# mLSTM block, routed experts, context mixing and gated feed-forward over tokens

A Trainium2 kernel in raw Bass, and a series of changes to it. Each change is traced through the code, then its result is given.

The kernel keeps the token activations `X` in SBUF as 16 tiles of 128 tokens and runs numbered stages over them, with one instruction stream per engine. Stage 1 is the mLSTM: `mlstm_tiles` loops over batches and four tiles per batch, and the Pool and Scalar engines prepare tile k + 1 before they finish tile k or k - 1. The later stages normalise `X` again, choose 4 of 16 experts per token, run the shared and routed experts on 256-row tiles, mix in a context product and end with a blocked feed-forward layer. Within a stage, engines are ordered by counting semaphores, many of which are waited on through `done(n, credit)`. Between stages, `stage_end` drains every engine and waits for all five, so that a later arena can reuse the bytes of an earlier one.

## The inputs

The reference program's inputs, by name, type and shape:

~~~text
x: float32 [4, 512, 512]
ctx_2048: float32 [4, 512, 512]
L0_xattn_Wi: float32 [1536, 16]
L0_xattn_bi: float32 [16]
L0_xattn_Wf: float32 [1536, 16]
L0_xattn_bf: float32 [16]
L0_xattn_ln_scale: float32 [512]
L0_ffn_router_w: float32 [16, 512]
L0_ffn_e_bias: float32 [16]
L0_ffn_gate_up_proj: float32 [16, 384, 512]
L0_ffn_down_proj: float32 [16, 512, 192]
L0_ffn_shared_gate_w: float32 [192, 512]
L0_ffn_shared_up_w: float32 [192, 512]
L0_ffn_shared_down_w: float32 [512, 192]
L1_ffn_w_gate: float32 [2048, 512]
L1_ffn_w_up: float32 [2048, 512]
L1_ffn_w_down: float32 [512, 2048]
~~~

## The kernel

This version passes the check below. Parts that the changes do not touch are left out, as marked.

~~~python
from contextlib import ExitStack, contextmanager
from itertools import chain
import concourse.bass as bass
from concourse import mybir
F32 = mybir.dt.float32
F32R = mybir.dt.float32r
BF16 = mybir.dt.bfloat16
I32 = mybir.dt.int32
U32 = mybir.dt.uint32
ALU = mybir.AluOpType
ACT = mybir.ActivationFunctionType
AX = mybir.AxisListType
P = 128
B, S, E = 4, 512, 512
NT = B * S // P
CPB = S // P
KC = E // P
NH, DH = 16, 32
HPG = P // DH
NG = NH // HPG
V1 = DH + 1
QSCALE = float(DH) ** -0.5
EPS_LN, EPS_H = 1e-5, 1e-6
NEG = -1e30
NE, TOPK, FI = 16, 4, 192
FH = FI // 2
MT = 256
SHARED_T = B * S // MT
ROUTED_T = (TOPK * B * S + NE * (MT - 1)) // MT
ETILES = SHARED_T + ROUTED_T
HALVES = 2 * ETILES
SHARED_ROWS = SHARED_T * MT
ROWS = ETILES * MT
ZROWS = (ROWS - SHARED_ROWS) // NT
ZP = ZROWS // 8
assert ZP * 8 * NT == ROWS - SHARED_ROWS and ZP <= P
HID = 2048
BLK = 256
NBLK = HID // BLK
HCB = BLK // P
XSCALE = float(S) ** -0.5
QK = 6
X_STEPS = 18
MLSTM_STEPS = 11
class Steps:
    def __init__(self, eng, sem):
        self.eng, self.sem, self.base, self.n = eng, sem, 0, 0
    def __call__(self, ins):
        ins.then_inc(self.sem, 1)
        self.n += 1
        self.eng.wait_ge(self.sem, self.base + self.n)
    def tell(self, ins):
        ins.then_inc(self.sem, 1)
        self.n += 1
    def before(self, k):
        self.eng.wait_ge(self.sem, self.base + self.n - k)
# ... lines 57 to 64 left out
def done(n, credit=2):
    return n + 1 + credit
class Arena:
    def __init__(self, nc, at):
        self.nc, self.at = nc, at
# ... lines 70 to 77 left out
def build(nc, x, ctx, ctxT, Wi, bi, Wf, bf, ln_scale, router_wT, e_bias, gate_upT, downT,
          w_gateT, w_upT, w_downT, out, stop=99):
    with ExitStack() as stack:
        def sem(name):
            return stack.enter_context(nc.semaphore(name))
        base = (nc.sbuf_base + 63) // 64 * 64
        keep = Arena(nc, base)
        X = keep("X", [P, NT, E])
        ident = keep("ident", [P, P])
        stats = keep("stats", [P, NT, 6])
        mv = keep("mv", [P, NT, 2])
        std = keep("std", [P, NT])
        rstd = keep("rstd", [P, NT])
        gain = keep("gain", [P, NT, NH])
        statsx = keep("statsx", [P, CPB, 6])
        mvx = keep("mvx", [P, CPB, 2])
        stdx = keep("stdx", [P, CPB])
        rstdx = keep("rstdx", [P, CPB])
        eps = keep("eps", [P, 2])
        slot = keep("slot", [P, NT, TOPK], U32)
        ck = keep("ck", [P, NT, TOPK])
        etab = keep("etab", [1, ETILES + 1], I32)
        pA, pB, pC, pD = [stack.enter_context(nc.psum_tensor(f"p{n}", [P, 2, 512], F32)) for n in "ABCD"]
        M_dram = nc.dram_tensor("M_dram", (P, S), F32, kind="Internal").ap()
        Xs = nc.dram_tensor("Xs", (ROWS, E), F32, kind="Internal").ap()
        Ys = nc.dram_tensor("Ys", (ROWS, E), F32, kind="Internal").ap()
# ... lines 104 to 117 left out
        IG = a1a("IG", [P, S])
        FG = a1a("FG", [P, S])
# ... lines 120 to 125 left out
        WQ = a1a("WQ", [P, S])
        WK = a1a("WK", [P, S])
        NR = a1a("NR", [P, S])
# ... lines 129 to 131 left out
        DG = a1a("DG", [P, CPB, P])
# ... lines 133 to 141 left out
        Cm = a1b("Cm", [P, 2, NH, P])
        St = a1b("St", [P, NH, V1])
        stm = a1b("stm", [P, NH, V1])
        h1 = a1b("h1", [P, NH, V1])
        sq = a1b("sq", [P, NH, DH])
        hsum = a1b("hsum", [P, NH])
        den = a1b("den", [P, NT, NH])
        vsum = a1b("vsum", [P, NT, NH])
        rec = a1b("rec", [P, NT, NH])
        a2 = Arena(nc, keep.at)
        xn2 = a2("xn2", [P, NT, E])
        xT2 = a2("xT2", [P, 2, KC, P])
        rw = a2("rw", [P, KC, NE])
        eb = a2("eb", [P, NE])
        sc = a2("sc", [P, NT, NE])
        sw = a2("sw", [P, NT, NE])
        eq = a2("eq", [P, NT, NE])
        oh = a2("oh", [P, TOPK, NT, NE])
        pr = a2("pr", [P, NT, NE])
        mx = a2("mx", [P, NT])
        ix = a2("ix", [P, NT])
        csum = a2("csum", [P, NT])
        crec = a2("crec", [P, NT])
        slf = a2("slf", [P, TOPK, NT])
        ckr = a2("ckr", [P, TOPK, NT])
        selb = a2("selb", [P, NT, NE], BF16)
        tri = a2("tri", [P, P], BF16)
        onesb = a2("onesb", [P, P], BF16)
        iotam = a2("iotam", [P, NE])
# ... lines 171 to 201 left out
        G = a4("G", [P, CPB, TOPK + 1, E])
# ... lines 203 to 258 left out
        k_hi_x, k_lo_x, v_hi_x, v_lo_x = [sem(n) for n in ("k_hi_x", "k_lo_x", "v_hi_x", "v_lo_x")]
        mvx_ready, stdx_ready, qf_ready, q_hi_x, q_lo_x = [sem(n) for n in ("mvx_ready", "stdx_ready", "qf_ready", "q_hi_x", "q_lo_x")]
        s_done, s_sig, s_hi_x, s_lo_x, o_done, o_added = [sem(n) for n in ("s_done", "s_sig", "s_hi_x", "s_lo_x", "o_done", "o_added")]
        xn4_ready, fT_done, f_hi_ready, f_lo_ready = [sem(n) for n in ("xn4_ready", "fT_done", "f_hi_ready", "f_lo_ready")]
        fw_loaded = [sem(f"fw_loaded{p}") for p in range(2)]
        fw_hi, fw_lo = sem("fw_hi"), sem("fw_lo")
        fgu, fsg_ready, fh_ready, fh_hi_ready, fh_lo_ready, fdn, fadd, next_stats = [
            sem(n) for n in ("fgu", "fsg_ready", "fh_ready", "fh_hi_ready", "fh_lo_ready", "fdn", "fadd", "next_stats")]
        out_written = sem("out_written")
        scaled_heads, mixed = sem("scaled_heads"), sem("mixed")
        ENGINES = 5
        def stage_end(eng, k):
            eng.drain().then_inc(stage_done[k], 1)
            eng.wait_ge(stage_done[k], ENGINES)
        def bc(ap, shape):
            while len(ap.shape) < len(shape):
                ap = ap.unsqueeze(len(ap.shape))
            return ap.to_broadcast(shape)
        def flat(ap):
            return ap.rearrange("p a b -> p (a b)")
        def heads(ap):
            return ap.rearrange("p (h d) -> p h d", h=NH)
        def heads_of(t):
            return qT[:, bass.ds(t, 1)].rearrange("p o k n -> p (o k n)").rearrange("p (h d) -> p h d", h=NH)
        def mlstm_tiles(loop):
            with loop(B - 1) as i:
                for k in range(1, CPB + 1):
                    yield i, k, True
            for k in range(1, CPB):
                yield B - 1, k, False
        def where(i, k):
            return CPB * i + k, i + k // CPB, k % CPB, k % 2, 48 * (2 * i + k // 2 + 1)
        E_LOOPS = (HALVES - 2) // 4 - 1
        S_LOOPS = 2 * SHARED_T // 4 - 1
        KEPT = 2 * S_LOOPS - 1
        def shared_steps(eng):
            with eng.Fori(0, S_LOOPS) as i:
                for k in range(1, 5):
                    yield i, k, True
        def routed_steps(eng):
            with eng.Fori(S_LOOPS, E_LOOPS) as i:
                for k in range(1, 5):
                    yield i, k, True
            for k in range(1, HALVES - 4 * E_LOOPS):
                yield E_LOOPS, k, False
        def both_steps(eng):
            yield from shared_steps(eng)
            yield from routed_steps(eng)
        def weights_loaded(i, m):
            skipped = 0 if isinstance(i, int) and 2 * i + m < 2 else S_LOOPS - m % 2
            return 32 * (i + m // 2 + 1 - skipped)
        def batch_steps(loop):
            with loop(B - 1) as b:
                yield b, True
            yield B - 1, False
        UNITS = NBLK * B
        F_LOOPS = (UNITS - B) // 8
        def ffn_first():
            for k in range(1, B):
                yield 0, k, True
        def ffn_steps(eng):
            with eng.Fori(0, F_LOOPS) as i:
                for k in range(B, B + 8):
                    yield i, k, True
            for k in range(B, UNITS - 8 * F_LOOPS):
                yield F_LOOPS, k, False
        def tbank(i):
            return (pC, pD)[i // 2][:, i % 2]
        block = stack.enter_context(nc.Block())
        @block.sync
        def _(sp):
            def store_X():
                for b in range(B):
                    sp.dma_start(out[b].rearrange("(i p) f -> p i f", p=P), X[:, CPB * b:CPB * (b + 1), :]).then_inc(out_written, 16)
                sp.wait_ge(out_written, 16 * B)
# ... lines 334 to 356 left out
                    zrow = sp.snap(t * ZROWS + SHARED_ROWS)
                    sp.wait_ge(qk_done, done(NG * (t - 2) + 3, QK))
                    sp.dma_start(kT[:, p], ctxT[bass.ds(b, 1), :, c * P:(c + 1) * P].rearrange("o (k p) s -> p (o k) s", p=P)).then_inc(tile_loaded[p], 16)
                    sp.dma_start(cx[:, p], ctx[bass.ds(b, 1), c * P:(c + 1) * P, :].rearrange("o p f -> p (o f)")).then_inc(tile_loaded[p], 16)
                    sp.dma_start(Mb[:, p], M_dram[bass.ds(b * 32, NH), c * P:(c + 1) * P].unsqueeze(0).to_broadcast([P, NH, P])).then_inc(tile_loaded[p], 16)
                    sp.dma_start(Xs[bass.ds(zrow, ZROWS), :].rearrange("(r p) f -> p r f", p=ZP),
                                 zero[0:ZP, :].unsqueeze(1).to_broadcast([ZP, 8, E])).then_inc(zero_filled, 16)
            sp.wait_ge(zero_filled, 16 * NT)
            stage_end(sp, 1)
            sp.dma_start(rw[:, :, :], router_wT.rearrange("(k p) e -> p k e", p=P)).then_inc(rout_loaded, 16)
            sp.dma_start(eb[:, :], e_bias.rearrange("(o f) -> o f", o=1).to_broadcast([P, NE])).then_inc(rout_loaded, 16)
            def load_rows(i, m):
                p, n = m % 2, 2 * i + m
                if not isinstance(i, int):
                    n = sp.snap(n)
                row, turned = n * MT, done(2 * n - 3, 3)
                sp.wait_ge(xT_e, turned)
                sp.sem_inc(sp_note, 1)
                sp.dma_start(xr[:, p], Xs[bass.ds(row, MT), :].rearrange("(q p) f -> p q f", p=P)).then_inc(xr_loaded[p], 16)
# ... lines 376 to 386 left out
            def store_half(i, k):
                u, q = 4 * i + k, k % 2
                sp.wait_ge(y_e, done(u))
                sp.dma_start(Ys[bass.ds(u * P, P), :], yo[:, q]).then_inc(ys_written[q], 16)
            load_weights(0, 0, e=0)
            load_weights(0, 1, e=0)
            sp.wait_ge(xn2_ready, NT)
            sp.dma_start(Xs[0:SHARED_ROWS, :].rearrange("(t p) f -> p t f", p=P), xn2[:, :, :]).then_inc(shared_stored, 16)
            sp.wait_ge(shared_stored, 16)
            for m in range(3):
# ... lines 397 to 403 left out
            for k in range(1, 5):
                if k == 2:
                    load_rows(S_LOOPS - 1, 3)
                if k == 4:
                    sp.wait_ge(etab_ready, 1)
                    load_weights(S_LOOPS - 1, 4)
                    sp.wait_ge(xs_written, 16 * NT * TOPK)
                    load_rows(S_LOOPS - 1, 4)
                store_half(S_LOOPS - 1, k - 1)
# ... lines 413 to 421 left out
            def load_k(b):
                sp.dma_start(cr[:, 0], ctx[bass.ds(b, 1)].rearrange("o (i p) f -> p (o i) f", p=P)).then_inc(k_loaded, 16)
            def load_v(b):
                sp.dma_start(cr[:, 1], ctxT[bass.ds(b, 1)].rearrange("o (k p) s -> p (o k) s", p=P)).then_inc(v_loaded, 16)
            def load_shared(b, i):
                sp.dma_start(G[:, i, TOPK, :], Ys[bass.ds((CPB * b + i) * P, P), :]).then_inc(gs_loaded[i], 16)
            for i in range(CPB):
                load_shared(0, i)
# ... lines 430 to 439 left out
            def load_block(i, p):
                blk = 2 * i + p
                sp.wait_ge(fw_hi, done(blk - 2))
                sp.wait_ge(fw_lo, done(blk - 2))
                for m, w in enumerate((w_gateT, w_upT, w_downT)):
                    sp.dma_start(w_raw[p][:, m], w[bass.ds(blk, 1)].rearrange("o p f -> p (o f)")).then_inc(fw_loaded[p], 16)
# ... lines 446 to 460 left out
        def _(pool):
# ... lines 462 to 489 left out
            def weighted_k(i, k):
                t, b, c, p, loads = where(i, k)
                if c < CPB - 1:
                    pool.wait_ge(tile_loaded[p], loads)
                    pool.wait_ge(qk_done, done(NG * (t - 2) + 3, QK))
                    pool.tensor_tensor(kw[:, p], heads(cx[:, p]), bc(tk[:, 1, c, bass.ds(b * 32, NH)], [P, NH, DH]),
                                       ALU.mult).then_inc(kw_ready, 1)
            def mask(i, k):
                t, b, c, p, loads = where(i, k)
                pool.wait_ge(arg_ready, done(t))
                pool.sem_inc(pool_note, 1)
                pool.affine_select(out=Dm[:, p], in_=Dm[:, p], compare_op=ALU.is_ge, fill=masked,
                                   base=0, pattern=[[0, NH], [1, P]], channel_multiplier=-1).then_inc(arg_masked, 1)
            def state(i, k):
                t, b, c, p, loads = where(i, k)
                if c < CPB - 1:
                    pool.wait_ge(inter_done, done(3 * b + c - 1))
                    if c > 0:
                        pool.tensor_tensor(St[:, :, :], St[:, :, :], bc(decB[:, c, bass.ds(b * 32, NH)], [P, NH, V1]),
                                           ALU.mult).then_inc(St_decayed, 1)
                        pool.wait_ge(St_decayed, 3 * b + c + 1)
                    pool.wait_ge(stm_ready, done(3 * b + c))
                    if c == 0:
                        pool.sem_inc(St_decayed, 1)
                        pool.tensor_copy(St[:, :, :], stm[:, :, :]).then_inc(St_ready, 1)
                    else:
                        pool.tensor_tensor(St[:, :, :], St[:, :, :], stm[:, :, :], ALU.add).then_inc(St_ready, 1)
            def scaled(i, k):
                t = CPB * i + k
                pool.wait_ge(sq_ready, done(t))
                pool.sem_inc(pool_note, 1)
                hc = heads_of(t)
                pool.tensor_tensor(hc, hc, heads(lnb[:, :]), ALU.mult).then_inc(hl_ready, 1)
            weighted_k(0, 0)
            mask(0, 0)
            weighted_k(0, 1)
            mask(0, 1)
            state(0, 0)
            for i, k, looped in mlstm_tiles(lambda n: pool.Fori(0, n)):
                more = looped or CPB * i + k + 1 < NT
                if more:
                    weighted_k(i, k + 1)
                    mask(i, k + 1)
                scaled(i, k - 1)
                state(i, k)
            scaled(0, NT - 1)
            stage_end(pool, 1)
            for g in range(1, B):
                gs = slice(CPB * g, CPB * (g + 1))
                pool.wait_ge(scaled_heads, g + 1)
                pool.wait_ge(mixed, g)
                pool.tensor_tensor(flat(X[:, gs, :]), flat(X[:, gs, :]), qT[:, gs].rearrange("p c k n -> p (c k n)"), ALU.add).then_inc(mixed, 1)
            pool.memset(onesb[:, :], 1.0)
            pool.memset(tri[:, :], 1.0)
            pool.memset(d0[:, :, :], 1.0)
            pool.memset(ton[:, :], 1.0)
            pool.iota(iota256[:, :], [[MT, 8]], base=0, channel_multiplier=0, allow_small_or_imprecise_dtypes=True)
            pool.iota(iotan[:, :], [[1, ETILES + 1]], base=0, channel_multiplier=0, allow_small_or_imprecise_dtypes=True)
            steps(pool.iota(iotam[:, :], [[1, NE]], base=-99, channel_multiplier=0, allow_small_or_imprecise_dtypes=True))
            pool.affine_select(out=tri[:, :], in_=tri[:, :], compare_op=ALU.is_gt, fill=0.0,
                               base=0, pattern=[[1, P]], channel_multiplier=-1)
# ... lines 551 to 553 left out
            def gu_split(i, m):
                p, n = m % 2, 2 * i + m
                pool.wait_ge(gw_hi, done(n))
                pool.tensor_tensor(gu_lo[:, p], gu_raw[:, p], gu_hi[:, p].bitcast(F32), ALU.subtract).then_inc(gw_lo, 1)
            def dn_split(i, m):
                p, n = m % 2, 2 * i + m
                pool.wait_ge(dw_hi, done(n))
                pool.tensor_tensor(dn_lo[:, p], dn_raw[:, p], dn_hi[:, p].bitcast(F32), ALU.subtract).then_inc(dw_lo, 1)
# ... lines 562 to 568 left out
            for t in range(NT):
                for k in range(TOPK):
                    pool.indirect_dma_start(out=Xs, out_offset=bass.IndirectOffsetOnAxis(ap=slot[:, t, k:k + 1], axis=0),
                                            in_=xn2[:, t, :], in_offset=None).then_inc(xs_written, 16)
            gu_split(S_LOOPS, 1)
            for i, k, looped in routed_steps(pool):
# ... lines 575 to 597 left out
            def w_split(i, m):
                p, blk = m % 2, 2 * i + m
                pool.wait_ge(fw_hi, done(blk))
                pool.tensor_tensor(w_lo[p][:, :, :], w_raw[p][:, :, :], w_hi[p][:, :, :].bitcast(F32), ALU.subtract).then_inc(fw_lo, 1)
# ... lines 602 to 605 left out
            def h_split(i, k):
                for j in range(HCB):
                    pool.wait_ge(fh_hi_ready, done(HCB * (8 * i + k) + j))
                    pool.tensor_tensor(fh_lo[:, k % 2, j], fh[:, j], fh_hi[:, k % 2, j].bitcast(F32), ALU.subtract).then_inc(fh_lo_ready, 1)
# ... lines 610 to 615 left out
        def _(act):
# ... lines 617 to 619 left out
            steps = Steps(act, act_step)
            def std_of(tiles):
                return act.activation(std[:, tiles], mv[:, tiles, 1], ACT.Sqrt, bias=eps[:, 0:1])
            act.wait_ge(consts_ready, 1)
            for b in range(B):
                act.wait_ge(mv_ready, b + 1)
                std_of(slice(CPB * b, CPB * (b + 1))).then_inc(std_ready, 1)
                for k in range(KC):
                    act.wait_ge(xT_done, KC * b + k + 1)
                    act.activation(qT[:, CPB * b:CPB * (b + 1), k], (pA, pB)[k // 2][:, k % 2].rearrange("p (i n) -> p i n", n=P), ACT.Copy).then_inc(xT_kept, 1)
            act.wait_ge(gates_kept, B)
            steps(act.activation(t1[:, :], FG[:, :], ACT.Abs))
            steps(act.activation(t2[:, :], t1[:, :], ACT.Exp, scale=-1.0))
            act.activation(t1[:, :], t2[:, :], ACT.Ln, bias=1.0).then_inc(lsig_ready, 1)
            act.wait_ge(aM_ready, 2)
            for c in range(CPB):
                cs = slice(c * P, (c + 1) * P)
                act.activation(WQ[:, cs], Mq[:, cs], ACT.Exp, bias=mprev[:, c:c + 1], scale=-1.0)
                act.activation(WK[:, cs], Aq[:, cs], ACT.Exp, bias=mneg[:, c:c + 1])
                act.activation(dec[:, c:c + 1], mprev[:, c:c + 1], ACT.Exp, bias=mneg[:, c:c + 1])
            act.activation(NR[:, :], t2[:, :], ACT.Exp, scale=-1.0).then_inc(exps_ready, 1)
            for q in range(4):
                act.wait_ge(tok_done, q + 1)
# ... lines 643 to 647 left out
            def prepare(i, k):
# ... lines 649 to 657 left out
                act.wait_ge(intra_done, done(t - 2))
                act.activation(v1[:, p, :, 0:DH], heads(cx[:, p]), ACT.Copy).then_inc(v1_ready, 1)
                act.wait_ge(arg_masked, done(t))
                act.activation(Dm[:, p], Dm[:, p], ACT.Exp).then_inc(D_ready, 1)
            def squares(i, k):
                t = CPB * i + k
                act.wait_ge(hc_ready, done(t))
                act.wait_ge(sq_used, done(t - 1))
                act.sem_inc(act_note, 1)
                act.activation(sq[:, :, :], heads_of(t), ACT.Square).then_inc(sq_ready, 1)
            prepare(0, 0)
            prepare(0, 1)
            for i, k, looped in mlstm_tiles(lambda n: act.Fori(0, n)):
                if looped or CPB * i + k + 1 < NT:
                    prepare(i, k + 1)
                squares(i, k - 1)
            squares(0, NT - 1)
            act.wait_ge(var_ready, 1)
            act.activation(flat(gain[:, :, :]), flat(vsum[:, :, :]), ACT.Sqrt).then_inc(std_h_ready, 1)
            stage_end(act, 1)
            for t in range(NT):
                if t % CPB == 0:
                    act.wait_ge(mv_ready, B + 1 + t // CPB)
                    std_of(slice(t, t + CPB)).then_inc(std_ready, 1)
                act.wait_ge(xT_done, KC * B + t + 1)
                if t >= 2:
                    act.wait_ge(sc_done, t - 1)
                act.activation(flat(xT2[:, t % 2]), pA[:, t % 2], ACT.Copy).then_inc(xT_kept, 1)
            def gu_split(i, m):
                p, n = m % 2, 2 * i + m
                act.wait_ge(ew_loaded[p], weights_loaded(i, m))
                act.wait_ge(gu_e, done(2 * n - 3, 3))
                act.activation(gu_hi[:, p], gu_raw[:, p], ACT.Copy).then_inc(gw_hi, 1)
            def dn_split(i, m):
                p, n = m % 2, 2 * i + m
                act.wait_ge(ew_loaded[p], weights_loaded(i, m))
                act.wait_ge(dn_e, done(2 * n - 3, 3))
                act.activation(dn_hi[:, p], dn_raw[:, p], ACT.Copy).then_inc(dw_hi, 1)
            def x_split(i, k):
                u, q = 4 * i + k, k % 2
                act.wait_ge(xT_e, done(u, 3))
                act.wait_ge(gu_e, done(u - 2, 3))
                act.activation(flat(x_hi[:, q]), pA[:, q], ACT.Copy).then_inc(x_hi_e, 1)
            def silu(i, k):
                u, q = 4 * i + k, k % 2
                act.wait_ge(gu_e, done(u, 3))
                act.wait_ge(hh_e, done(u - 2))
                act.activation(sg[:, q], pB[:, q, 0:FI], ACT.Silu).then_inc(sg_e, 1)
            def h_split(i, k):
                u, q = 4 * i + k, k % 2
                act.wait_ge(hT_e, done(u))
                act.wait_ge(dn_e, done(u - 2, 3))
                act.activation(flat(h_hi[:, q]), pC[0:FH, q, 0:2 * P], ACT.Copy).then_inc(h_hi_e, 1)
            def y_keep(i, k):
                u, q = 4 * i + k, k % 2
                act.wait_ge(dn_e, done(u, 3))
                act.wait_ge(ys_written[q], 16 * (2 * i + k // 2 + 1))
                act.activation(yo[:, q], pD[:, q], ACT.Copy).then_inc(y_e, 1)
            def step(i, k, looped):
                h_split(i, k - 1)
                if looped or 4 * i + k + 1 < HALVES:
                    x_split(i, k + 1)
            def step_end(i, k):
                silu(i, k)
                y_keep(i, k - 1)
            act.wait_ge(sc_done, NT)
            act.activation(flat(sc[:, :, :]), pC[:, 0, 0:NT * NE], ACT.Sigmoid).then_inc(sc_ready, 1)
            for m in range(2):
                gu_split(0, m)
                dn_split(0, m)
            for s in (gw_hi, dw_hi):
                act.wait_ge(s, done(1))
                act.sem_inc(s, KEPT)
            x_split(0, 0)
            x_split(0, 1)
            silu(0, 0)
            for i, k, looped in shared_steps(act):
                step(i, k, looped)
                step_end(i, k)
            gu_split(S_LOOPS, 1)
            for i, k, looped in routed_steps(act):
                step(i, k, looped)
                if k % 2 == 1 and (looped or 2 * i + (k + 1) // 2 < ETILES):
# ... lines 741 to 747 left out
            def k_split(b):
                act.wait_ge(k_loaded, 16 * (b + 1))
                act.activation(k_hi[:, :, :], cr[:, 0], ACT.Copy).then_inc(k_hi_x, 1)
            def v_split(b):
                act.wait_ge(v_loaded, 16 * (b + 1))
                act.activation(v_hi[:, :, :], cr[:, 1], ACT.Copy).then_inc(v_hi_x, 1)
            def q_split(b):
                act.wait_ge(mvx_ready, b + 1)
                act.activation(stdx[:, :], mvx[:, :, 1], ACT.Sqrt, bias=eps[:, 0:1]).then_inc(stdx_ready, 1)
                act.wait_ge(qf_ready, b + 1)
                act.activation(q_hi[:, :, :], qf[:, :, :], ACT.Copy).then_inc(q_hi_x, 1)
# ... lines 759 to 761 left out
            for b, more in batch_steps(lambda n: act.Fori(0, n)):
                for n in range(KC):
                    act.wait_ge(s_done, KC * b + n + 1)
                    act.activation(sf[:, n], pA[:, n % 2], ACT.Sigmoid, scale=XSCALE).then_inc(s_sig, 1)
                    act.wait_ge(s_sig, done(KC * b + n))
                    act.activation(s_hi[:, n], sf[:, n], ACT.Copy).then_inc(s_hi_x, 1)
# ... lines 768 to 772 left out
            def w_split(i, m):
                p, blk = m % 2, 2 * i + m
                act.wait_ge(fw_loaded[p], 48 * (i + m // 2 + 1))
                act.wait_ge(fdn, done(4 * (4 * blk - 5) + 3, 20))
                act.activation(w_hi[p][:, :, :], w_raw[p][:, :, :], ACT.Copy).then_inc(fw_hi, 1)
            w_split(0, 0)
            stage_end(act, 4)
            if stop <= 4:
                return
            act.wait_ge(mv_ready, 2 * B + 1)
            std_of(slice(0, NT)).then_inc(std_ready, 1)
            def f_split(g):
                for i in range(CPB):
                    t = CPB * g + i
                    act.wait_ge(fT_done, t + 1)
                    act.activation(f_hi[:, :, t * P:(t + 1) * P], tbank(i).rearrange("p (k n) -> p k n", k=KC), ACT.Copy).then_inc(f_hi_ready, 1)
            def gated(i, k):
                v = 8 * i + k
                for j in range(HCB):
# ... lines 792 to 812 left out
        def _(dve):
# ... lines 814 to 817 left out
            def gates_keep(b):
                dve.wait_ge(gates_done, b + 1)
                dve.tensor_scalar(IG[32 * b:32 * b + NH, :], pC[0:NH, b % 2], gb[0:NH, 0:1], None, ALU.add)
                dve.tensor_scalar(FG[32 * b:32 * b + NH, :], pC[32:32 + NH, b % 2], gb[32:32 + NH, 0:1], None, ALU.add).then_inc(gates_kept, 1)
            def f_split(g):
                for i in range(CPB):
                    t = CPB * g + i
                    dve.wait_ge(f_hi_ready, t + 1)
                    ts = slice(t * P, (t + 1) * P)
                    dve.tensor_tensor(f_lo[:, :, ts], tbank(i).rearrange("p (k n) -> p k n", k=KC), f_hi[:, :, ts].bitcast(F32),
                                      ALU.subtract).then_inc(f_lo_ready, 1)
            def stats_of(t):
                steps(dve.bn_stats(stats[:, t, :], X[:, t, :]))
                return dve.bn_aggr(mv[:, t, :], stats[:, t, :])
            def normed(dst, t):
                return dve.tensor_scalar(dst, X[:, t, :], mv[:, t, 0:1], rstd[:, t:t + 1], ALU.subtract, ALU.mult)
            dve.wait_ge(small_loaded, 80)
            dve.tensor_tensor(wg[:, KC:2 * KC, :], wg[:, KC:2 * KC, :], wg[:, 2 * KC:, :], ALU.add).then_inc(wg_ready, 1)
            for b in range(B):
                dve.wait_ge(x_loaded[b], 16)
                for i in range(CPB):
                    ins = stats_of(CPB * b + i)
                ins.then_inc(mv_ready, 1)
                dve.wait_ge(mv_ready, b + 1)
                dve.wait_ge(std_ready, b + 1)
                steps(dve.reciprocal(rstd[:, CPB * b:CPB * (b + 1)], std[:, CPB * b:CPB * (b + 1)]))
                if b >= 2:
# ... lines 845 to 868 left out
            def exponents(i, k):
                t, b, c, p, loads = where(i, k)
                dve.wait_ge(tile_loaded[p], loads)
                dve.tensor_tensor(Dm[:, p], bc(tk[:, 3, c, bass.ds(b * 32, NH)], [P, NH, P]), Mb[:, p], ALU.subtract).then_inc(arg_ready, 1)
            def weights(i, k, groups):
# ... lines 874 to 876 left out
                for j in groups:
                    dve.wait_ge(qk_done, done(NG * t + j, QK))
                    dve.tensor_tensor(Cm[:, p, HPG * j:HPG * (j + 1), :], Dm[:, p, HPG * j:HPG * (j + 1), :],
                                      pA[:, j % 2].rearrange("p (i s) -> p i s", i=HPG), ALU.mult).then_inc(C_ready, 1)
            def state_part(i, k):
                t, b, c, p, loads = where(i, k)
                if c < CPB - 1:
                    dve.wait_ge(st_done, done(3 * b + c))
                    dve.wait_ge(St_ready, done(3 * b + c - 1))
                    dve.tensor_tensor(stm[:, :, :].rearrange("p (j h) e -> p j (h e)", j=2), pD[:, :, 0:8 * V1],
                                      mask264[:, :, :].rearrange("p h e -> p (h e)").unsqueeze(1).to_broadcast([P, 2, 8 * V1]),
                                      ALU.mult).then_inc(stm_ready, 1)
            OUT = pB[:, :, 0:8 * V1].rearrange("p j (h e) -> p j h e", e=V1)
            INT = pC[:, :, 0:8 * V1].rearrange("p j (h e) -> p j h e", e=V1)
# ... lines 891 to 902 left out
            def center(i, k):
# ... lines 904 to 906 left out
                dve.scalar_tensor_tensor(out=heads_of(t), in0=bc(hsum[:, :], [P, NH, DH]), scalar=-1.0 / DH, in1=h1[:, :, 0:DH],
                                         op0=ALU.mult, op1=ALU.add).then_inc(hc_ready, 1)
                steps(dve.tensor_copy(den[:, bass.ds(t, 1), :].rearrange("p o h -> p (o h)"), h1[:, :, DH]))
            def variance(i, k):
                t = CPB * i + k
                dve.wait_ge(sq_ready, done(t))
                dve.tensor_reduce(vsum[:, bass.ds(t, 1), :].rearrange("p o h -> p (o h)"), sq[:, :, :], AX.X, ALU.add).then_inc(sq_used, 1)
# ... lines 914 to 934 left out
            steps(dve.tensor_tensor(den4, den4, nrm, ALU.max))
            steps(dve.tensor_scalar(dn, dn, EPS_H, None, ALU.add))
            steps(dve.reciprocal(rc, dn))
            steps(dve.tensor_tensor(dn, rc, rc, ALU.mult))
            steps(dve.scalar_tensor_tensor(out=vs, in0=vs, scalar=1.0 / DH, in1=dn, op0=ALU.mult, op1=ALU.mult))
            dve.tensor_scalar(vs, vs, EPS_H, None, ALU.add).then_inc(var_ready, 1)
            dve.wait_ge(std_h_ready, 1)
            steps(dve.reciprocal(vs, gn))
            steps(dve.tensor_tensor(gn, rc, vs, ALU.mult))
            stage_end(dve, 1)
            def gained(g):
                gs = slice(CPB * g, CPB * (g + 1))
                hy = qT[:, gs].rearrange("p c k n -> p c (k n)").rearrange("p c (h d) -> p c h d", h=NH)
                dve.tensor_tensor(hy, hy, bc(gain[:, gs, :], [P, CPB, NH, DH]), ALU.mult).then_inc(scaled_heads, 1)
            def stats_r(g):
                dve.wait_ge(mixed, g + 1)
                for i in range(CPB):
                    ins = dve.bn_stats(stats[:, CPB * g + i, :], X[:, CPB * g + i, :])
                steps(ins)
                for i in range(CPB):
                    ins = dve.bn_aggr(mv[:, CPB * g + i, :], stats[:, CPB * g + i, :])
                ins.then_inc(mv_ready, 1)
            def norm_r(g):
                gs = slice(CPB * g, CPB * (g + 1))
                dve.wait_ge(mv_ready, B + 1 + g)
                dve.wait_ge(std_ready, B + 1 + g)
                steps(dve.reciprocal(rstd[:, gs], std[:, gs]))
                for t in range(CPB * g, CPB * (g + 1)):
                    normed(xn2[:, t, :], t).then_inc(xn2_ready, 1)
            gained(0)
            dve.wait_ge(scaled_heads, 1)
            dve.tensor_tensor(flat(X[:, 0:CPB, :]), flat(X[:, 0:CPB, :]), qT[:, 0:CPB].rearrange("p c k n -> p (c k n)"), ALU.add).then_inc(mixed, 1)
            gained(1)
            stats_r(0)
            gained(2)
            norm_r(0)
            gained(3)
            for g in range(1, B):
                stats_r(g)
                norm_r(g)
            dve.wait_ge(rout_loaded, 32)
            dve.wait_ge(consts_ready, 3)
            dve.wait_ge(sc_ready, 1)
            steps(dve.tensor_tensor(sw[:, :, :], sc[:, :, :], eb[:, :].unsqueeze(1).to_broadcast([P, NT, NE]), ALU.add))
            iot = iotam[:, :].unsqueeze(1).to_broadcast([P, NT, NE])
            for k in range(TOPK):
                steps(dve.tensor_reduce(mx[:, :], sw[:, :, :], AX.X, ALU.max))
                steps(dve.tensor_tensor(eq[:, :, :], sw[:, :, :], bc(mx[:, :], [P, NT, NE]), ALU.is_equal))
                steps(dve.tensor_tensor(eq[:, :, :], eq[:, :, :], iot, ALU.mult))
# ... lines 984 to 1016 left out
            def x_split(i, k):
                u, q = 4 * i + k, k % 2
                dve.wait_ge(x_hi_e, done(u))
                dve.tensor_tensor(flat(x_lo[:, q]), pA[:, q], flat(x_hi[:, q]).bitcast(F32), ALU.subtract).then_inc(x_lo_e, 1)
            def gate(i, k):
                u, q = 4 * i + k, k % 2
                dve.wait_ge(sg_e, done(u))
                dve.wait_ge(hT_e, done(u - 2))
                dve.tensor_tensor(hh[:, q], sg[:, q], pB[:, q, FI:2 * FI], ALU.mult).then_inc(hh_e, 1)
            def h_split(i, k):
                u, q = 4 * i + k, k % 2
                dve.wait_ge(h_hi_e, done(u))
                dve.tensor_tensor(flat(h_lo[:, q]), pC[0:FH, q, 0:2 * P], flat(h_hi[:, q]).bitcast(F32), ALU.subtract).then_inc(h_lo_e, 1)
            x_split(0, 0)
            x_split(0, 1)
# ... lines 1032 to 1039 left out
            def token_rows(t):
                return X[:, bass.ds(t, 1), :].rearrange("p o f -> p (o f)")
            def combine(b, tiles):
                for i in tiles:
                    t = CPB * b + i
                    dve.wait_ge(gs_loaded[i], 16 * (b + 1))
                    dve.wait_ge(g_loaded[i], 16 * TOPK * (b + 1))
                    steps.tell(dve.tensor_tensor(token_rows(t), token_rows(t), G[:, i, TOPK, :], ALU.add))
                for k in range(TOPK):
# ... lines 1049 to 1074 left out
            def q_split(b):
                dve.wait_ge(q_hi_x, b + 1)
                dve.tensor_tensor(q_lo[:, :, :], qf[:, :, :], q_hi[:, :, :].bitcast(F32), ALU.subtract).then_inc(q_lo_x, 1)
            def add_x(b, tiles):
                for i in tiles:
                    dve.wait_ge(o_done, done(CPB * b + i))
                    dve.tensor_tensor(token_rows(CPB * b + i), token_rows(CPB * b + i), pB[:, i % 2], ALU.add).then_inc(o_added, 1)
            def stats_next(b, tiles):
                dve.wait_ge(o_added, done(CPB * b + tiles[-1]))
                dve.sem_inc(dve_note, 1)
                for i in tiles:
                    dve.bn_stats(stats[:, bass.ds(CPB * b + i, 1), :].rearrange("p o f -> p (o f)"), token_rows(CPB * b + i)).then_inc(next_stats, 1)
            combine(0, range(0, 2))
            combine(0, range(2, CPB))
# ... lines 1089 to 1107 left out
                    q_split(b + 1)
                stats_next(b, range(3, CPB))
            dve.wait_ge(next_stats, NT)
            for t in range(NT):
                ins = dve.bn_aggr(mv[:, t, :], stats[:, t, :])
            ins.then_inc(mv_ready, 1)
            stage_end(dve, 4)
            if stop <= 4:
                return
            dve.wait_ge(mv_ready, 2 * B + 1)
            dve.wait_ge(std_ready, 2 * B + 1)
            steps(dve.reciprocal(rstd[:, :], std[:, :]))
            def norm_f(g):
                if g >= 1:
                    dve.wait_ge(fT_done, CPB * g)
                for i in range(CPB):
                    normed(xn4[:, i], CPB * g + i).then_inc(xn4_ready, 1)
            def gate_f(i, k):
                for j in range(HCB):
                    w = HCB * (8 * i + k) + j
                    dve.wait_ge(fsg_ready, done(w))
                    dve.wait_ge(fh_lo_ready, done(w - 2))
                    dve.tensor_tensor(fh[:, j], fsg[:, j], pB[:, j], ALU.mult).then_inc(fh_ready, 1)
            def add_f(i, k):
                v = 8 * i + k
                for tt in range(CPB):
                    t = CPB * (k % 4) + tt
                    dve.wait_ge(fdn, done(4 * v + tt, 20))
                    dve.tensor_tensor(X[:, t, :], X[:, t, :], (pC, pD)[tt // 2][:, tt % 2], ALU.add).then_inc(fadd, 1)
            for g in range(2):
                norm_f(g)
# ... lines 1139 to 1153 left out
        def _(pe):
# ... lines 1155 to 1191 left out
            pe.wait_ge(dg_ready, 1)
            pe.matmul(pC[:, 0], onesf[:, 0:P], flat(DG[:, :, :]), start=True, stop=True).then_inc(tok_done, 1)
            stage_end(pe, 0)
            def products(i, k):
                t, b, c, p, loads = where(i, k)
                pe.wait_ge(tile_loaded[p], loads)
                pe.wait_ge(qe_ready, done(t))
                for j in range(NG):
                    pe.wait_ge(C_ready, done(NG * t + j - 2))
                    pe.matmul(pA[:, j % 2], kT[:, p, j], flat(qe[:, p, j]), start=True, stop=True).then_inc(qk_done, 1)
                    if j == 1:
                        state_products(i, k)
                for h in range(NH):
                    if h % HPG == 0:
                        pe.wait_ge(C_ready, done(NG * t + h // HPG))
                    ins = pe.matmul(pB[:, h // 8, h % 8 * V1:(h % 8 + 1) * V1], Cm[:, p, h, :], v1[:, p, h, :], start=True, stop=True)
                ins.then_inc(intra_done, 1)
# ... lines 1209 to 1222 left out
                    pe.wait_ge(stm_ready, done(3 * b + c - 1))
                    for j in range(NG):
                        ins = pe.matmul(pD[:, j // 2, j % 2 * w:(j % 2 + 1) * w], flat(kw[:, p, HPG * j:HPG * (j + 1), :]),
                                        flat(v1[:, p, HPG * j:HPG * (j + 1), :]), start=True, stop=True)
                    ins.then_inc(st_done, 1)
            products(0, 0)
            for i, k, looped in mlstm_tiles(lambda n: pe.Fori(0, n)):
                products(i, k)
            stage_end(pe, 1)
            def scores(t):
                pe.wait_ge(xT_kept, KC * B + t + 1)
                for k in range(KC):
                    ins = pe.matmul(pC[:, 0, t * NE:(t + 1) * NE], xT2[:, t % 2, k], rw[:, k, :], start=k == 0, stop=k == KC - 1)
                ins.then_inc(sc_done, 1)
            pe.wait_ge(rout_loaded, 32)
            for t in range(NT):
                pe.wait_ge(xn2_ready, t + 1)
                if t >= 2:
                    pe.wait_ge(xT_kept, KC * B + t - 1)
# ... lines 1242 to 1249 left out
            for t in range(NT):
                pe.matmul(pC[:, 1, t * NE:(t + 1) * NE], tri[:, :], selb[:, t, :], start=True, stop=True)
            pe.matmul(pC[:, 1, 256:512], onesb[:, :], flat(selb[:, :, :]), start=True, stop=True).then_inc(pos_done, 1)
            def x_turn(i, k):
                u, q, wp = 4 * i + k, k % 2, k // 2 % 2
# ... lines 1255 to 1259 left out
            def gate_up(i, k):
                u, q, wp, n = 4 * i + k, k % 2, k // 2 % 2, 2 * i + k // 2
                pe.wait_ge(x_lo_e, done(u))
                pe.wait_ge(gw_lo, done(n))
                pe.wait_ge(hh_e, done(u - 2))
                product3(pB[:, q, 0:2 * FI], [((x_hi[:, q, c], x_lo[:, q, c]), (gu_hi[:, wp, c], gu_lo[:, wp, c])) for c in range(KC)]).then_inc(gu_e, 1)
# ... lines 1266 to 1323 left out
                        def w(t_, c):
                            return t_[wp][:, m, c * BLK + j * P:c * BLK + (j + 1) * P]
# ... lines 1326 to 1355 left out
def kernel(**inputs):
# ... lines 1357 to 1361 left out
    args = [nc.dram_tensor(n, a.shape, mybir.dt.from_np(a.dtype), kind="ExternalInput").ap() for n, a in arrays.items()]
    out = nc.dram_tensor("out", (B, S, E), F32, kind="ExternalOutput").ap()
# ... lines 1364 to 1383 left out
~~~

## The check

Each version is built for the chip and then run in the instruction-level simulator with its race detector on. The run must end, and the outputs must be finite and agree with the reference within bounds. A version can fail by a data race (a PSUM bank conflict among them), a semaphore race, a deadlock, NaN or inf, wrong values, a read of memory that it has not written, or a refusal by the build. The simulator fills memory that was never written with NaN and refuses most reads of bytes that still belong to an earlier tile.

## Change 1, to the kernel above

~~~diff
--- before.py
+++ after.py
@@ -538,7 +538,7 @@
                 gs = slice(CPB * g, CPB * (g + 1))
                 pool.wait_ge(scaled_heads, g + 1)
                 pool.wait_ge(mixed, g)
-                pool.tensor_tensor(flat(X[:, gs, :]), flat(X[:, gs, :]), qT[:, gs].rearrange("p c k n -> p (c k n)"), ALU.add).then_inc(mixed, 1)
+                pool.tensor_tensor(flat(X[:, gs, :]), flat(X[:, gs, :]), flat(xn2[:, gs, :]), ALU.add).then_inc(mixed, 1)
             pool.memset(onesb[:, :], 1.0)
             pool.memset(tri[:, :], 1.0)
             pool.memset(d0[:, :, :], 1.0)
@@ -944,7 +944,7 @@
             stage_end(dve, 1)
             def gained(g):
                 gs = slice(CPB * g, CPB * (g + 1))
-                hy = qT[:, gs].rearrange("p c k n -> p c (k n)").rearrange("p c (h d) -> p c h d", h=NH)
+                hy = xn2[:, gs, :].rearrange("p c (h d) -> p c h d", h=NH)
                 dve.tensor_tensor(hy, hy, bc(gain[:, gs, :], [P, CPB, NH, DH]), ALU.mult).then_inc(scaled_heads, 1)
             def stats_r(g):
                 dve.wait_ge(mixed, g + 1)
@@ -963,7 +963,7 @@
                     normed(xn2[:, t, :], t).then_inc(xn2_ready, 1)
             gained(0)
             dve.wait_ge(scaled_heads, 1)
-            dve.tensor_tensor(flat(X[:, 0:CPB, :]), flat(X[:, 0:CPB, :]), qT[:, 0:CPB].rearrange("p c k n -> p (c k n)"), ALU.add).then_inc(mixed, 1)
+            dve.tensor_tensor(flat(X[:, 0:CPB, :]), flat(X[:, 0:CPB, :]), flat(xn2[:, 0:CPB, :]), ALU.add).then_inc(mixed, 1)
             gained(1)
             stats_r(0)
             gained(2)
~~~

The change makes `gained` and the residual adds into `X`, on both the Pool and Vector engines, take the head outputs from `xn2` instead of `qT`. Two things are to be checked: whether `xn2` holds, as its own written bytes, the head outputs that `scaled` leaves through `heads_of`, and whether each `norm_r` write of `xn2` comes after the add that reads the same group.

`scaled` multiplies `heads_of(t)` in place, and `heads_of` returns a view of `qT`, so the 16 head tiles lie in `qT`. `xn2` is a different tile, the first one of `a2 = Arena(nc, keep.at)`. `qT` is not among the printed `keep` tiles, which places it in the region that `a2` uses again. Apart from `gained`, which now multiplies it in place, the only printed instruction that writes `xn2` is `normed(xn2[:, t, :], t)` in `norm_r`.

After `stage_end(dve, 1)` the Vector engine first runs `gained(0)`, which now reads `xn2[:, 0:4, :]` to multiply it in place. The first `norm_r` stands behind `gained(0)`, the group 0 add, `gained(1)`, `stats_r(0)` and `gained(2)`. At that read nothing has been written as `xn2`; the bytes still belong to `qT`, and the check refuses the read. Ownership is the check's rule, apart from the values: both tiles hold 16 × 512 fp32 per partition, so with equal bases the head outputs would be there.

The second place holds: `norm_r(g)` waits for `mv_ready` at `B + 1 + g`, which `stats_r(g)` raises only after `mixed` reaches `g + 1`.

Verdict: it reads memory that it has not written, or goes out of bounds.

Result: the version read memory that it had not written, or went out of bounds.

~~~text
RuntimeError: Attempt to read data for sbuf tensor xn2_108 (id: 65) accessed memory that's potentially conflicting with
  - qT_64 (line 74, 
~~~

## Change 2, to the kernel above

~~~diff
--- before.py
+++ after.py
@@ -265,7 +265,7 @@
         fgu, fsg_ready, fh_ready, fh_hi_ready, fh_lo_ready, fdn, fadd, next_stats = [
             sem(n) for n in ("fgu", "fsg_ready", "fh_ready", "fh_hi_ready", "fh_lo_ready", "fdn", "fadd", "next_stats")]
         out_written = sem("out_written")
-        scaled_heads, mixed = sem("scaled_heads"), sem("mixed")
+        mixed = sem("mixed")
         ENGINES = 5
         def stage_end(eng, k):
             eng.drain().then_inc(stage_done[k], 1)
@@ -363,6 +363,9 @@
                                  zero[0:ZP, :].unsqueeze(1).to_broadcast([ZP, 8, E])).then_inc(zero_filled, 16)
             sp.wait_ge(zero_filled, 16 * NT)
             stage_end(sp, 1)
+            if stop <= 1:
+                store_X()
+                return
             sp.dma_start(rw[:, :, :], router_wT.rearrange("(k p) e -> p k e", p=P)).then_inc(rout_loaded, 16)
             sp.dma_start(eb[:, :], e_bias.rearrange("(o f) -> o f", o=1).to_broadcast([P, NE])).then_inc(rout_loaded, 16)
             def load_rows(i, m):
@@ -534,11 +537,8 @@
                 state(i, k)
             scaled(0, NT - 1)
             stage_end(pool, 1)
-            for g in range(1, B):
-                gs = slice(CPB * g, CPB * (g + 1))
-                pool.wait_ge(scaled_heads, g + 1)
-                pool.wait_ge(mixed, g)
-                pool.tensor_tensor(flat(X[:, gs, :]), flat(X[:, gs, :]), qT[:, gs].rearrange("p c k n -> p (c k n)"), ALU.add).then_inc(mixed, 1)
+            if stop <= 1:
+                return
             pool.memset(onesb[:, :], 1.0)
             pool.memset(tri[:, :], 1.0)
             pool.memset(d0[:, :, :], 1.0)
@@ -675,10 +675,11 @@
             act.wait_ge(var_ready, 1)
             act.activation(flat(gain[:, :, :]), flat(vsum[:, :, :]), ACT.Sqrt).then_inc(std_h_ready, 1)
             stage_end(act, 1)
+            if stop <= 1:
+                return
+            act.wait_ge(mv_ready, B + 1)
+            std_of(slice(0, NT)).then_inc(std_ready, 1)
             for t in range(NT):
-                if t % CPB == 0:
-                    act.wait_ge(mv_ready, B + 1 + t // CPB)
-                    std_of(slice(t, t + CPB)).then_inc(std_ready, 1)
                 act.wait_ge(xT_done, KC * B + t + 1)
                 if t >= 2:
                     act.wait_ge(sc_done, t - 1)
@@ -720,14 +721,14 @@
             def step_end(i, k):
                 silu(i, k)
                 y_keep(i, k - 1)
-            act.wait_ge(sc_done, NT)
-            act.activation(flat(sc[:, :, :]), pC[:, 0, 0:NT * NE], ACT.Sigmoid).then_inc(sc_ready, 1)
             for m in range(2):
                 gu_split(0, m)
                 dn_split(0, m)
             for s in (gw_hi, dw_hi):
                 act.wait_ge(s, done(1))
                 act.sem_inc(s, KEPT)
+            act.wait_ge(sc_done, NT)
+            act.activation(flat(sc[:, :, :]), pC[:, 0, 0:NT * NE], ACT.Sigmoid).then_inc(sc_ready, 1)
             x_split(0, 0)
             x_split(0, 1)
             silu(0, 0)
@@ -779,7 +780,7 @@
             stage_end(act, 4)
             if stop <= 4:
                 return
-            act.wait_ge(mv_ready, 2 * B + 1)
+            act.wait_ge(mv_ready, B + 2)
             std_of(slice(0, NT)).then_inc(std_ready, 1)
             def f_split(g):
                 for i in range(CPB):
@@ -941,37 +942,23 @@
             dve.wait_ge(std_h_ready, 1)
             steps(dve.reciprocal(vs, gn))
             steps(dve.tensor_tensor(gn, rc, vs, ALU.mult))
+            dve.wait_ge(hl_ready, done(NT - 1))
+            for t in range(NT):
+                hy = flat(qT[:, t]).rearrange("p (h d) -> p h d", h=NH)
+                steps(dve.tensor_tensor(hy, hy, bc(gain[:, t, :], [P, NH, DH]), ALU.mult))
+                dve.tensor_tensor(X[:, t, :], X[:, t, :], flat(qT[:, t]), ALU.add).then_inc(mixed, 1)
+            dve.wait_ge(mixed, NT)
             stage_end(dve, 1)
-            def gained(g):
-                gs = slice(CPB * g, CPB * (g + 1))
-                hy = qT[:, gs].rearrange("p c k n -> p c (k n)").rearrange("p c (h d) -> p c h d", h=NH)
-                dve.tensor_tensor(hy, hy, bc(gain[:, gs, :], [P, CPB, NH, DH]), ALU.mult).then_inc(scaled_heads, 1)
-            def stats_r(g):
-                dve.wait_ge(mixed, g + 1)
-                for i in range(CPB):
-                    ins = dve.bn_stats(stats[:, CPB * g + i, :], X[:, CPB * g + i, :])
-                steps(ins)
-                for i in range(CPB):
-                    ins = dve.bn_aggr(mv[:, CPB * g + i, :], stats[:, CPB * g + i, :])
-                ins.then_inc(mv_ready, 1)
-            def norm_r(g):
-                gs = slice(CPB * g, CPB * (g + 1))
-                dve.wait_ge(mv_ready, B + 1 + g)
-                dve.wait_ge(std_ready, B + 1 + g)
-                steps(dve.reciprocal(rstd[:, gs], std[:, gs]))
-                for t in range(CPB * g, CPB * (g + 1)):
-                    normed(xn2[:, t, :], t).then_inc(xn2_ready, 1)
-            gained(0)
-            dve.wait_ge(scaled_heads, 1)
-            dve.tensor_tensor(flat(X[:, 0:CPB, :]), flat(X[:, 0:CPB, :]), qT[:, 0:CPB].rearrange("p c k n -> p (c k n)"), ALU.add).then_inc(mixed, 1)
-            gained(1)
-            stats_r(0)
-            gained(2)
-            norm_r(0)
-            gained(3)
-            for g in range(1, B):
-                stats_r(g)
-                norm_r(g)
+            if stop <= 1:
+                return
+            for t in range(NT):
+                ins = stats_of(t)
+            ins.then_inc(mv_ready, 1)
+            dve.wait_ge(mv_ready, B + 1)
+            dve.wait_ge(std_ready, B + 1)
+            steps(dve.reciprocal(rstd[:, :], std[:, :]))
+            for t in range(NT):
+                normed(xn2[:, t, :], t).then_inc(xn2_ready, 1)
             dve.wait_ge(rout_loaded, 32)
             dve.wait_ge(consts_ready, 3)
             dve.wait_ge(sc_ready, 1)
@@ -1114,8 +1101,8 @@
             stage_end(dve, 4)
             if stop <= 4:
                 return
-            dve.wait_ge(mv_ready, 2 * B + 1)
-            dve.wait_ge(std_ready, 2 * B + 1)
+            dve.wait_ge(mv_ready, B + 2)
+            dve.wait_ge(std_ready, B + 2)
             steps(dve.reciprocal(rstd[:, :], std[:, :]))
             def norm_f(g):
                 if g >= 1:
@@ -1229,6 +1216,8 @@
             for i, k, looped in mlstm_tiles(lambda n: pe.Fori(0, n)):
                 products(i, k)
             stage_end(pe, 1)
+            if stop <= 1:
+                return
             def scores(t):
                 pe.wait_ge(xT_kept, KC * B + t + 1)
                 for k in range(KC):
~~~

The change moves the head gain and residual add to the Vector engine before stage 1 ends, normalises all tiles at once, adds `stop <= 1` exits and places the `sc` sigmoid after the first weight splits. Two things are to be checked: whether `hl_ready` at `done(NT - 1)` covers every `scaled` write of `qT`, and whether the new `mv_ready` and `std_ready` thresholds match their increments.

`mlstm_tiles` yields 3 × 4 + 3 = 15 steps, each with one `scaled(i, k - 1)`, and `scaled(0, NT - 1)` is the sixteenth. Each adds 1 to `hl_ready` on the multiply itself; the Trainium skill (PSUM — Partial Sum Buffer) says that such an update fires on completion. `done(NT - 1)` is 15 + 1 + 2 = 18: sixteen increments above the credit of 2 that `done` counts. That credit shows in `act.wait_ge(sq_used, done(t - 1))`, which asks for 2 before tile 0 raises anything. The wait therefore needs all sixteen writes of `qT`. Each gain multiply goes through `steps` before its add reads it, and `mixed` reaches `NT` before `stage_end(dve, 1)`.

`mv_ready` gets 4 increments in stage 0, one after the `stats_of` loop and one before `stage_end(dve, 4)`, so 5 and 6. Both engines wait for `B + 1` and `B + 2`. `std_ready` gets 4, 1 and 1, and its waits match.

The splits now ahead of the sigmoid need `ew_loaded` and only credit values of `gu_e` and `dn_e`. `stop` defaults to 99, and with that value no new exit is taken.

Verdict: it passes the check.

Result: the version passed the check.

## Change 3, on top of change 2

~~~diff
--- before.py
+++ after.py
@@ -88,7 +88,6 @@
         mv = keep("mv", [P, NT, 2])
         std = keep("std", [P, NT])
         rstd = keep("rstd", [P, NT])
-        gain = keep("gain", [P, NT, NH])
         statsx = keep("statsx", [P, CPB, 6])
         mvx = keep("mvx", [P, CPB, 2])
         stdx = keep("stdx", [P, CPB])
@@ -148,6 +147,7 @@
         den = a1b("den", [P, NT, NH])
         vsum = a1b("vsum", [P, NT, NH])
         rec = a1b("rec", [P, NT, NH])
+        gain = a1b("gain", [P, NT, NH])
         a2 = Arena(nc, keep.at)
         xn2 = a2("xn2", [P, NT, E])
         xT2 = a2("xT2", [P, 2, KC, P])
~~~

The change moves the allocation of `gain` from the `keep` arena to the end of the `a1b` arena, which also shifts where the later arenas start. Two things are to be checked: whether every write and read of `gain` finishes before a later stage's tile reuses its bytes, and whether the enlarged `a1b` fits in memory without covering bytes still in use.

In the version it starts from, `gain` is written by the Scalar `Sqrt` behind `var_ready` and finished by the Vector steps on `gn`. It is last read by the sixteen multiplies with `bc(gain[:, t, :], [P, NH, DH])`. Each multiply goes through `steps`, the Vector engine then waits for `mixed` at `NT`, and all of this precedes `stage_end(dve, 1)`. `stage_end` drains an engine and holds it until `stage_done[1]` has 5 increments. The `a2` tiles, written behind it, meet no pending access to `gain`, and no later printed line names it.

`gain` takes 16 × 16 × 4 = 1024 bytes per partition. `keep` gives up exactly that, a multiple of 64, so the arenas behind it start 1024 bytes lower. `a1b` gains the same 1024 bytes after `rec`, so its end stays at the old address and no `a1b` tile is covered. The first write of `gain`, behind `var_ready`, comes in stage 1, after the drain that ends stage 0, so tiles that only stage 0 uses are finished too. The `keep` tiles from `statsx` to `etab` move down as one block and stay disjoint. `xn2` also moves, but it is first written after stage 1, when `qT` has had its last read.

Verdict: it passes the check.

Result: the version passed the check.

## Change 4, to the kernel above

~~~diff
--- before.py
+++ after.py
@@ -530,8 +530,8 @@
                 if more:
                     weighted_k(i, k + 1)
                     mask(i, k + 1)
+                state(i, k)
                 scaled(i, k - 1)
-                state(i, k)
             scaled(0, NT - 1)
             stage_end(pool, 1)
             for g in range(1, B):
@@ -627,6 +627,7 @@
                 for k in range(KC):
                     act.wait_ge(xT_done, KC * b + k + 1)
                     act.activation(qT[:, CPB * b:CPB * (b + 1), k], (pA, pB)[k // 2][:, k % 2].rearrange("p (i n) -> p i n", n=P), ACT.Copy).then_inc(xT_kept, 1)
+            act.activation(t2[:, 0:1], eps[:, 0:1], ACT.Exp)
             act.wait_ge(gates_kept, B)
             steps(act.activation(t1[:, :], FG[:, :], ACT.Abs))
             steps(act.activation(t2[:, :], t1[:, :], ACT.Exp, scale=-1.0))
~~~

The change makes the Pool engine run `state(i, k)` before `scaled(i, k - 1)` in the loop, and adds a one-column `Exp` from `eps` into `t2` before the `gates_kept` wait. Two things are to be checked: whether `state`'s waits on `inter_done` and `stm_ready` can be met before that `scaled` increments `hl_ready`, and whether the `t2` write is ordered against other accesses to its bytes.

`state(i, k)` waits on `inter_done`, `St_decayed` and `stm_ready`. `stm_ready` is raised by `state_part`, which waits on `st_done` and on `St_ready` from the previous `state`, already ahead in Pool's order. `st_done` comes from `products(i, k)`, whose printed waits are `tile_loaded`, `qe_ready`, `C_ready` and, before the state matmuls, `stm_ready` of the part before; their Pool inputs `weighted_k` and `mask` for this tile were issued one step earlier. The line that raises `inter_done` is left out, but no printed wait of this version names `hl_ready` at all, and `squares`, which feeds `scaled`, waits on `hc_ready` and `sq_used`. So `state` can finish while `scaled(i, k - 1)` is still behind it. The two share no tile: one uses `St`, `stm` and `decB`, the other `qT` and `lnb`. `hl_ready` still gets 16 increments.

The new `Exp` reads `eps[:, 0:1]`, which `std_of` already uses as bias after `consts_ready`, and writes one column of `t2`. The next printed access to `t2` is the full `Exp` on the same engine. The Trainium skill (PSUM — Partial Sum Buffer) calls the ScalarE queue strict FIFO, and between the two stands the `Abs` whose completion `steps` awaits. The full `Exp` then overwrites the column before `Ln` reads it.

Verdict: it passes the check.

Result: the version passed the check.
